# A change to a kernel

A Trainium2 kernel in raw Bass. Each change is traced through the code before it is run; then its result is given, and at the end why.

## The inputs

The reference program's inputs, by name, type and shape:

~~~text
L0_attn_h: float32 [2, 2048, 256]
L0_attn_gamma: float32 [256]
L0_attn_beta: float32 [256]
L0_attn_Wq: float32 [256, 1024]
L0_attn_bq: float32 [1024]
L0_attn_Wk: float32 [256, 1024]
L0_attn_bk: float32 [1024]
L0_attn_Wv: float32 [256, 1024]
L0_attn_bv: float32 [1024]
L0_attn_Wo: float32 [1024, 256]
L0_attn_bo: float32 [256]
L0_ffn_w_gate: int32 [768, 256]
L0_ffn_w_up: int32 [768, 256]
L0_ffn_w_down: int32 [256, 768]
~~~

## The kernel

This version passes the check below. Parts that the changes do not touch are left out, as marked.

~~~python
from contextlib import ExitStack
import concourse.bass as bass
from concourse import mybir
ALU = mybir.AluOpType
ACT = mybir.ActivationFunctionType
AX = mybir.AxisListType
F32 = mybir.dt.float32
F32R = mybir.dt.float32r
BF16 = mybir.dt.bfloat16
I32 = mybir.dt.int32
P = 128
BATCH, SEQ, DM = 2, 2048, 256
HEADS, DK = 16, 64
HALF = DK // 2
HID = 768
PAIRS = HEADS // 2
TT = SEQ // P
KC = DM // P
MC = HID // P
QK = 2 * P
TG = 4
GROUPS = TT // TG
NB = 512
BLOCKS = SEQ // NB
OC = HEADS * DK // P
SCALE = DK ** -0.5
DEQ = 1.0 / 127.0
EPS = 1e-5
MASKED = -1e30
UNITS = [(b, j, max(0, j - 4 * b) * P) for b in range(BLOCKS) for j in range(4 * b + 4)]
NU = len(UNITS)
MUNITS = [(t, c, min(NB, (t + 1) * P - c * NB)) for t in range(TT) for c in range(t // 4 + 1)]
NM = len(MUNITS)
GU = 2
NG = NU // GU
AHEAD = 18
SLOTS = 5
CHUNKS = BATCH * GROUPS
HALF_TILES = TG // 2
TURNS = GROUPS * KC
EARLY = 4
STAT_TILES = [(TG * g, TG * (g + 1)) for g in range(GROUPS)] + [(TT, 2 * TT)]
def units_to(b):
    return sum(4 * a + 4 for a in range(b))
XUSE = {0: "R3", 1: "M1", 2: "R0", 3: "Q0", 4: "K0", 5: "M2", 6: "R1", 7: "Q1", 8: "K1", 9: "V0", 10: "Q2", 11: "M3",
        12: "R2", 13: "K2", 14: "V1", 15: "Q3", 16: "V2", 17: "K3", 18: "V3", 19: "M0"}
SUMMED = {g: int(x[1]) for g, x in XUSE.items() if x[0] == "R"}
TURN_M = {g: int(x[1]) for g, x in XUSE.items() if x[0] == "M"}
PIECE = {g: (int(x[1]), "QK".index(x[0])) for g, x in XUSE.items() if x[0] in "QK"}
V_GROUPS = [g for g, x in XUSE.items() if x[0] == "V"]
BACK_PLACES = {6: [(9, 0), (10, 1), (11, 1), (13, 1), (14, 0), (15, 1), (16, 0), (18, 0)],
               7: [(3, 1), (5, 1), (8, 1), (9, 0), (11, 1), (14, 0), (16, 0), (18, 0)]}
V_PIECES = {it: {} for it in range(2 * PAIRS)}
for it in range(4):
    V_PIECES[it] = {(g, 0): (TT + 4 * it + i, 4 * it + i) for i, g in enumerate(V_GROUPS)}
    V_PIECES[PAIRS + it] = {(g, 0): (3 * TT + 4 * it + i, 4 * it + i) for i, g in enumerate(V_GROUPS)}
for it, places in BACK_PLACES.items():
    V_PIECES[it] = {place: (2 * TT + 8 * (it - 6) + i, 8 * (it - 6) + i) for i, place in enumerate(places)}
WV_LOAD = {(0, 2): 2, (0, 5): 3, (5, 3): 4, (5, 6): 5, (8, 2): 6, (8, 5): 7}
WV_SPLIT = {(0, 4): 2, (0, 7): 3, (5, 5): 4, (5, 8): 5, (8, 4): 6, (8, 7): 7}
def v_stored_for(it, chunk):
    return 0 if it < 4 else TT * (it // 4 - 1) + 4 * (chunk + 1)
EVICTED = {(g + 1) % NG: blk for g, blk in SUMMED.items()}
M_COUNT = [1 if g in (1, 5, 11, 19) else 3 if g in (3, 8, 13, 15) else 2 for g in range(NG)]
FIRST_MAXIMA = [range(4, 8), range(8, 12), range(12, 15), range(15, 18), range(18, 21), range(21, 24), range(24, 27),
                range(27, 31), range(31, 34), range(34, 37), range(37, 40)]
BLOCK_ENDS = [(units_to(b + 1) - 1) // GU for b in range(BLOCKS)]
HN_SPLIT = {(6, 7): 0, (6, 11): 1, (6, 16): 2, (7, 1): 3}
HN_LOAD = {(6, 5): 0, (6, 9): 1, (6, 14): 2, (6, 18): 3}
FFN_SPLIT = {5: 0, 7: 1, 9: 2, 11: 3}
OUT_SPLIT = {g: range(g - 12, g - 11) for g in range(12, 20)}
def postln_block_kernel(nc, h, gamma, beta, wqkv, bqk, bv, wo, bo, wgate_t, wup_t, wdown_t,
                        cos, sin, ident, masks, attn, hn_far, v_far, out):
    h, out = h.rearrange("b s d -> (b s) d"), out.rearrange("b s d -> (b s) d")
    with ExitStack() as ctx:
        def sb(name, shape, dt):
            return ctx.enter_context(nc.sbuf_tensor(name, shape, dt))
        def sem(name):
            return ctx.enter_context(nc.semaphore(name))
        with nc.sbuf_tensor("o_first_hi", [P, OC * NB], F32R) as o_first_hi:
# ... lines 81 to 107 left out
        with ExitStack() as ctx_attn:
            def sba(name, shape, dt):
                return ctx_attn.enter_context(nc.sbuf_tensor(name, shape, dt))
            with nc.sbuf_tensor("hn_place", [P, 2, KC, SEQ], F32) as hn_place:
# ... lines 112 to 124 left out
            with nc.sbuf_tensor("qk1_place", [P, 2, KC, SEQ], F32) as qk1_place:
# ... lines 126 to 136 left out
        def split_sb(name, n):
            t = sb(name, [P, 2, n], F32R)
            return [t[:, 0, :], t[:, 1, :]]
# ... lines 140 to 144 left out
        with nc.sbuf_tensor("o_first_lo", [P, OC * NB], F32R) as o_first_lo:
# ... lines 146 to 162 left out
        with ExitStack() as ctx_ps:
            s_ps = ctx_ps.enter_context(nc.psum_tensor("s_ps", [P, 4, NB], F32))
            m_ps = ctx_ps.enter_context(nc.psum_tensor("m_ps", [P, 2, NB], F32))
            o_ps = ctx_ps.enter_context(nc.psum_tensor("o_ps", [P, NB], F32))
            x_ps = ctx_ps.enter_context(nc.psum_tensor("x_ps", [P, NB], F32))
# ... lines 168 to 170 left out
        gu_ps = ctx.enter_context(nc.psum_tensor("gu_ps", [P, 4, 512], F32))
        y_ps = ctx.enter_context(nc.psum_tensor("y_ps", [P, TG * DM], F32))[:, :]
        z_ps = ctx.enter_context(nc.psum_tensor("z_ps", [P, TG * DM], F32))[:, :]
# ... lines 174 to 258 left out
        FIRST, MIDDLE, SWITCH, LAST = "first", "middle", "switch", "last"
        def each_pair(engine, pair):
            kinds = {0: FIRST, PAIRS - 1: SWITCH, 2 * PAIRS - 1: LAST}
            for it in range(2 * PAIRS):
                pair(kinds.get(it, MIDDLE), it, it % 2, it % PAIRS, it // PAIRS)
        FINAL = 2 * PAIRS - 1
        def group_units(g):
            return range(GU * g, GU * g + GU)
        def group_maxima(kind, g):
            ns = range(AHEAD + sum(M_COUNT[:g]), AHEAD + sum(M_COUNT[:g + 1]))
            if kind is FIRST and ns[-1] < NM:
                return FIRST_MAXIMA[g]
            return ns if kind is not LAST or ns[-1] < NM else []
        block = ctx.enter_context(nc.Block())
        @block.sync
        def _(sp):
            def load_input(batch):
                for g in range(GROUPS):
                    r0 = batch * SEQ + g * TG * P
                    sp.dma_start(h_all[batch][:, TG * g:TG * (g + 1), :],
                                 h[r0:r0 + TG * P, :].rearrange("(t p) d -> p t d", p=P))\
                      .then_inc(h_in[batch * GROUPS + g], 16)
            def load_w(cols):
                for j in range(2):
                    sp.dma_start(w_raw[:, :, j, :],
                                 wqkv[j, :, bass.ds(cols, P)].rearrange("(k p) n -> p k n", p=P)).then_inc(w_in, 16)
            def load_b(pr, par):
                sp.dma_start(b_qk[:, par, :], bqk[pr:pr + 1, :, :].rearrange("a p j -> p (a j)")).then_inc(b_in, 16)
            def load_wv(n, dst):
                four, k = n // KC % 2, n % KC
                sp.dma_start(dst, wqkv[2, k * P:(k + 1) * P, four * NB:(four + 1) * NB]).then_inc(wv_in, 16)
            def load_v(it, c0, c1, done):
                here, cols = slice(TG * c0, TG * c1), slice(it % 4 * P, (it % 4 + 1) * P)
                sp.dma_start(v[it % 2][:, here, :], v_far[it // 4, here, :, cols].rearrange("t p n -> p t n"))\
                  .then_inc(done, 16)
            def store_v(it, place):
                if place in V_PIECES[it]:
                    n, t = V_PIECES[it][place]
                    sp.wait_ge(v_done, n + 1)
                    sp.dma_start(v_far[n // TT, t, :, :], v_part[:, :]).then_inc(v_stored, 16)
            def load_ffn(dst, src, k, done):
                sp.dma_start(dst.rearrange("p (k n) -> p k n", k=k),
                             src.rearrange("(k p) n -> p k n", p=P)).then_inc(done, 16)
            def load_o(rows):
                sp.dma_start(o_raw[:, :, :], attn[:, bass.ds(rows, NB)].rearrange("(k p) n -> p k n", p=P))\
                  .then_inc(o_in, 16)
            def load_h(rows):
                sp.dma_start(h_g.rearrange("p (t d) -> p t d", t=TG),
                             h[bass.ds(rows, TG * P), :].rearrange("(t p) d -> p t d", p=P)).then_inc(hg_in, 16)
            def store_out(rows):
                sp.dma_start(out[bass.ds(rows, TG * P), :].rearrange("(t p) d -> p t d", p=P),
                             out_g.rearrange("p (t d) -> p t d", t=TG)).then_inc(out_stored, 16)
            def swap_halves(n, c, a):
                done = ((n * BLOCKS + c) * 2 + (a + 1))
                sp.wait_ge(qk_raw, done)
                for p in range(0, P, HALF):
                    q = p + HALF if p % DK == 0 else p - HALF
                    sp.dma_start(rot[p:p + HALF, a, :], qr[q:q + HALF, a, :]).then_inc(rot_in[a][c % 2], 16)
            def store_attn(it, head_rows, batch, blk):
                done = (it * BLOCKS + (blk + 2))
                sp.wait_ge(normed, done)
                n0 = batch * SEQ + blk * NB
                sp.dma_start(attn[bass.ds(head_rows, P), n0:n0 + NB], o_sum[:, :]).then_inc(o_stored, 16)
            def pair(kind, it, par, pr, batch):
                rows = (pr * P)
                for g in range(NG):
# ... lines 325 to 331 left out
                    if g == 2 and kind is not LAST:
                        coming = 1 if kind is SWITCH else pr + 2
                        split, coming, cols = (it + 2), (coming), (coming * P)
                        sp.wait_ge(w_lo, split)
# ... lines 336 to 347 left out
                    if g == 2:
                        if v_stored_for(it, 3) > 0:
                            sp.wait_ge(v_stored, 16 * v_stored_for(it, 3))
                        load_v(it, 3, 4, v_in3)
                    if g == 1 and kind is not FIRST:
                        turn = isinstance(pr, int) and pr == 0
                        store_attn(it - 1, (PAIRS - 1) * P if turn else (pr * P - P), batch - turn, BLOCKS - 1)
                    if g == 1 and kind is not LAST:
                        sp.wait_ge(pv_done, max(it * NG, 1))
# ... lines 357 to 436 left out
        def _(pool):
            pool.wait_ge(primed, 1)
            def next_rows(t):
                nc.gpsimd.tensor_scalar(h_all[1][:, t, :], h_all[1][:, t, :], mv[:, TT + t, 0:1],
                                        rstd[:, TT + t:TT + t + 1], ALU.subtract, ALU.mult).then_inc(next_norm, 1)
            def pair(kind, it, par, pr, batch):
                for u in range(NU):
# ... lines 444 to 446 left out
                    pool.wait_ge(exped, it * NU + (u + 1))
                    if j <= 1 and (kind is not FIRST or blk >= 2):
                        pool.wait_ge(r_done, it * BLOCKS + (blk - 1))
                    for a in range(2):
# ... lines 451 to 457 left out
                        elif j == 1:
                            last = nc.gpsimd.tensor_tensor(sums, pt[:, (u - 1) % SLOTS, a, q0:NB], probs, ALU.add)
                            if a == 1:
                                last.then_inc(summed, 4 if blk > 0 else 3)
                        else:
                            pool.wait_ge(summed, it * (2 * NU) + (2 * u + a - 1))
                            nc.gpsimd.tensor_tensor(sums, sums, probs, ALU.add).then_inc(summed, 1)
            pool.wait_ge(a_rstd, len(STAT_TILES))
            for t in range(TT):
                next_rows(t)
            each_pair(pool, pair)
        @block.scalar
        def _(act):
            act.wait_ge(primed, 1)
            def root_input(n):
                t0, t1 = STAT_TILES[n]
                act.wait_ge(a_eps, n + 1)
                nc.scalar.activation(std[:, t0:t1], mv[:, t0:t1, 1], ACT.Sqrt).then_inc(a_std, 1)
            def weights(n, first=False):
                act.wait_ge(w_in, n * 32 + 32)
                if not first:
                    act.wait_ge(qk_proj, n * (2 * BLOCKS))
                nc.scalar.activation(w_hl[:, 0, :, :], w_raw[:, :, :, :].rearrange("p k j n -> p k (j n)"), ACT.Copy)\
                  .then_inc(w_hi, 1)
            def piece_hi(n, c, a, par):
                act.wait_ge(roped, n * (2 * BLOCKS) + (2 * c + a + 1))
                nc.scalar.activation(qk[par][:, a, NB * c:NB * (c + 1)], qc[:, c % 2, a, :], ACT.Copy)\
                  .then_inc(qk_hi, 1)
            def shifts(n, blk):
                act.wait_ge(m_turned, n * BLOCKS + (blk + 1))
                nc.scalar.activation(aux[:, :], x_ps[:, :], ACT.Copy).then_inc(aux_done, 1)
            def evict_o(n, blk):
                act.wait_ge(pv_done, n * NG + (BLOCK_ENDS[blk] + 1))
                act.wait_ge(o_stored, (n * BLOCKS + blk) * 16 + 16)
                nc.scalar.activation(o_sum[:, :], o_ps[:, :], ACT.Copy).then_inc(o_out, 1)
            def exp_unit(kind, it, u):
                blk, j, q0 = UNITS[u]
                if kind is not FIRST or u >= SLOTS:
                    act.wait_ge(pv_done, it * NG + ((u - SLOTS) // GU + 1))
                    act.wait_ge(summed, it * (2 * NU) + 2 * (u - SLOTS + 1))
                if kind is FIRST and u == 0:
                    act.wait_ge(a_turned, 2 * TURNS)
                act.wait_ge(scored, it * NU + (u + 1))
                two = 2 * (u % 2)
                nc.scalar.activation(pt[:, u % SLOTS, :, q0:NB], s_ps[:, two:two + 2, q0:NB], ACT.Exp, scale=SCALE)\
                  .then_inc(exped, 1)
            def split_wv(n, raw):
                if n >= KC:
                    act.wait_ge(v_proj, TT * (n // KC))
                act.wait_ge(wv_in, 16 * max(n + 1, KC))
                nc.scalar.activation(wv_hl[:, 0, n % KC, :], raw, ACT.Copy).then_inc(wv_hi, 1)
            def evict_v(n, bank, dst):
                act.wait_ge(v_proj, n + 1)
                nc.scalar.activation(dst, bank, ACT.Copy).then_inc(v_done, 1)
            def evict_v_first(c):
                for t in range(TG * c, TG * (c + 1)):
                    if t >= 4:
                        act.wait_ge(v_put[t % 4], 16 * (t // 4))
                    evict_v(t, v_bank[t % 2], v_parts[t % 4])
            def evict_v_piece(it, place):
                if place in V_PIECES[it]:
                    n = V_PIECES[it][place][0]
                    if n > TT:
                        act.wait_ge(v_stored, 16 * (n - TT))
                    evict_v(n, x_ps[:, :], v_part[:, :])
            def attn_hi(c, k, dst=o_t):
                act.wait_ge(o_in, c * 16 + 16)
                if dst is o_t:
                    act.wait_ge(y_done, c)
                nc.scalar.activation(dst[0][:, 512 * k:512 * (k + 1)], o_raw[:, k, :], ACT.Identity, bias=b_v[:, k:k + 1])\
                  .then_inc(c_hi, 1)
            def split_ffn(n):
                if n == 0:
                    act.wait_ge(wo_in, 16)
                else:
                    act.wait_ge(cw_in, 48)
                dst, raw = ((wo_hl, wo_raw), (wg_hl, wg_raw), (wu_hl, wu_raw), (wd_hl, wd_raw))[n]
                nc.scalar.activation(dst[0], raw, ACT.Copy).then_inc(cw_hi, 1)
            def pair(kind, it, par, pr, batch):
                for g in range(NG):
                    if g in EVICTED and (g != 1 or kind is not FIRST):
                        evict_o(it - 1 if g == 1 else it, EVICTED[g])
                    if g == 5 and kind is FIRST:
                        act.wait_ge(hn_stored, 16 * BLOCKS)
                    if g - 2 in PIECE and kind is not LAST:
# ... lines 543 to 546 left out
                    if g == 0 and kind is not LAST:
                        weights(it + 1)
                    if g in TURN_M and (g != NG - 1 or kind is not LAST):
                        shifts(it + 1 if g == NG - 1 else it, TURN_M[g])
                    evict_v_piece(it, (g, 0))
                    if (it, g) in WV_SPLIT:
# ... lines 553 to 562 left out
            def affine(i):
                g, k = i // KC, i % KC
                act.wait_ge(a_turned, i + 1)
                if i >= 2:
                    act.wait_ge(a_lo, i - 1)
                nc.scalar.activation(hn_f[i % 2], a_bank[i % 2], ACT.Identity,
                                     bias=bet[:, k:k + 1], scale=gam[:, k:k + 1]).then_inc(a_affine, 1)
                act.wait_ge(a_affine, i + 1)
                nc.scalar.activation(hn[:, 0, k, NB * g:NB * (g + 1)], hn_f[i % 2], ACT.Copy).then_inc(a_hi, 1)
            def next_affine(i):
                g, k = i // KC, i % KC
                act.wait_ge(a_turned, TURNS + i + 1)
                nc.scalar.activation(hn_next[:, k, NB * g:NB * (g + 1)], a_bank[i % 2], ACT.Identity,
                                     bias=bet[:, k:k + 1], scale=gam[:, k:k + 1]).then_inc(a_affine, 1)
            def next_hi(c, k):
                act.wait_ge(hn_in[c], 16)
                nc.scalar.activation(hn[:, 0, k, NB * c:NB * (c + 1)], hn_back[:, k, NB * c:NB * (c + 1)], ACT.Copy)\
                  .then_inc(a_hi, 1)
            def rounded(c):
                for a in range(2):
                    piece_hi(0, c, a, 0)
            root_input(0)
            root_input(1)
            weights(0, first=True)
            root_input(2)
            act.wait_ge(ln_in, 16 * 3)
            affine(0)
            affine(1)
            split_wv(0, wv_raw[:, :])
            split_wv(1, v_part[:, :])
            affine(2)
            affine(3)
            root_input(3)
            evict_v_first(0)
            affine(4)
            affine(5)
            evict_v_first(1)
            affine(6)
            affine(7)
            rounded(0)
            root_input(4)
            evict_v_first(2)
            rounded(1)
            evict_v_first(3)
            rounded(2)
            rounded(3)
            shifts(0, 0)
            for i in range(TURNS):
                next_affine(i)
            each_pair(act, pair)
            evict_o(FINAL, BLOCKS - 1)
            def root(n):
                act.wait_ge(ln_eps, n + 1)
                nc.scalar.activation(ln_dev[:, :], ln_mv[:, :, 1], ACT.Sqrt).then_inc(ln_std, 1)
            def x1_in(c, keep, kept_before=True):
                for k in range(KC):
                    act.wait_ge(x_turned, c * KC + (k + 1))
                    nc.scalar.activation(x1_t[0][:, 512 * k:512 * (k + 1)], gu_bank[2 + k], ACT.Copy).then_inc(x_hi, 1)
                if kept_before:
                    act.wait_ge(z_added, c)
                nc.scalar.activation(x1_keep[keep], x1_g, ACT.Copy).then_inc(x_kept, 1)
            def hidden(c, ahead):
                if ahead is not None:
                    for k in range(EARLY):
                        attn_hi(ahead, k)
                for m in range(MC + 1):
                    if m < MC:
                        act.wait_ge(gate_up, c * MC + (m + 1))
                        if m >= 2:
                            act.wait_ge(hid_done, c * MC + (m - 1))
                        nc.scalar.activation(silu_g[m % 2], gu_bank[2 - 2 * (m % 2)], ACT.Silu, scale=DEQ)\
                          .then_inc(silu_done, 1)
                    if m >= 1:
                        act.wait_ge(hid_done, c * MC + m)
                        nc.scalar.activation(hid_t[0][:, 512 * (m - 1):512 * m], hid_f[(m - 1) % 2], ACT.Copy)\
                          .then_inc(hid_hi, 1)
                    if ahead is not None and EARLY + m < OC:
                        attn_hi(ahead, EARLY + m)
            def cycle(c, par, ahead=None):
                hidden(c, ahead)
                x1_in(c + 1, 1 - par)
                root(c * 2 + 1)
                if ahead is not None:
                    root(c * 2 + 2)
            root(0)
            x1_in(0, 0, False)
            act.wait_ge(pv_done, 2 * PAIRS * NG)
            act.wait_ge(r_done, 2 * PAIRS * BLOCKS)
            act.wait_ge(o_stored, 16 * BLOCKS * 2 * PAIRS + 16)
            hidden(0, 1)
            root(1)
            for k in range(OC):
                attn_hi(2, k)
            x1_in(1, 1, False)
            root(2)
            with act.Fori(0, (CHUNKS - 4) // 2) as two:
                cycle(two * 2 + 1, 1, two * 2 + 3)
                cycle(two * 2 + 2, 0, two * 2 + 4)
            cycle(CHUNKS - 3, 1, CHUNKS - 1)
            cycle(CHUNKS - 2, 0)
            hidden(CHUNKS - 1, None)
            for n in range(2 * CHUNKS - 2, 2 * CHUNKS + 1):
                root(n)
        @block.vector
        def _(dve):
            nc.vector.memset(mz[:, :, :], 0.0).then_inc(normed, 1)
            nc.vector.memset(ones_f[:, :], 1.0).then_inc(o_stored, 16)
            nc.vector.memset(ones_r[:, :].bitcast(F32), 1.0).then_inc(out_stored, 16)
            nc.vector.memset(r_i[:, :], 0.0).then_inc(tile_done, 1)
            nc.vector.memset(pause[:, :], 0.0).then_inc(z_added, 1)
            nc.vector.memset(rstd[:, :], 0.0).then_inc(primed, 1)
            def input_stats(t):
                if t % TG == 0:
                    dve.wait_ge(h_in[t // TG], 16)
                nc.vector.bn_stats(stats[:, t, :], h_all[t // TT][:, t % TT, :]).then_inc(a_stats, 1)
            def input_var(n):
                t0, t1 = STAT_TILES[n]
                dve.wait_ge(a_stats, t1)
                nc.vector.memset(pause[:, :], 0.0).then_inc(a_aggr, 1)
                for t in range(t0, t1):
                    nc.vector.bn_aggr(mv[:, t, :], stats[:, t, :]).then_inc(a_aggr, 1)
                dve.wait_ge(a_aggr, t1 + n + 1)
                nc.vector.tensor_scalar(mv[:, t0:t1, 1], mv[:, t0:t1, 1], EPS, None, ALU.add).then_inc(a_eps, 1)
            def input_inv(n):
                t0, t1 = STAT_TILES[n]
                dve.wait_ge(a_std, n + 1)
                nc.vector.reciprocal(rstd[:, t0:t1], std[:, t0:t1]).then_inc(a_rstd, 1)
            def input_group(g):
                for t in range(TG * g, TG * (g + 1)):
                    input_stats(t)
                if g < GROUPS:
                    input_var(g)
            def input_rows(g):
                input_inv(g)
                dve.wait_ge(a_rstd, g + 1)
                for t in range(TG * g, TG * (g + 1)):
                    nc.vector.tensor_scalar(h_all[0][:, t, :], h_all[0][:, t, :], mv[:, t, 0:1], rstd[:, t:t + 1],
                                            ALU.subtract, ALU.mult).then_inc(a_norm, 1)
            def weights(n):
                dve.wait_ge(w_hi, n + 1)
                nc.vector.tensor_tensor(w_hl[:, 1, :, :], w_raw[:, :, :, :].rearrange("p k j n -> p k (j n)"),
                                        w_hl[:, 0, :, :].bitcast(F32), ALU.subtract).then_inc(w_lo, 1)
            def maximum(n, m):
                t, c, w = MUNITS[m]
                dve.wait_ge(m_scored, n * NM + (m + 1))
                parts = t // TG + 1
                dst = mc[:, t // TG, t % TG, :] if parts == 1 else mpart[:, t % 2, :, c]
                nc.vector.tensor_reduce(dst, m_ps[:, :, 0:w], AX.X, ALU.max, negate=True).then_inc(maxed, 1)
                if parts > 1 and c == parts - 1:
                    dve.wait_ge(maxed, n * NM + (m + 1))
                    nc.vector.tensor_reduce(mc[:, t // TG, t % TG, :], mpart[:, t % 2, :, 0:parts],
                                            AX.X, ALU.min).then_inc(m_rows, 1)
            def spread(n, blk, first=False):
                if blk == 0:
                    dve.wait_ge(maxed, n * NM + TG)
                else:
                    dve.wait_ge(m_rows, n * (TT - TG) + TG * blk)
                if not first:
                    dve.wait_ge(m_turned, n * BLOCKS + blk)
                nc.vector.tensor_copy(mz[:, :, :].rearrange("p t (a d) -> p t a d", a=2)[:, :, :, 0], mc[:, blk, :, :])\
                  .then_inc(mz_done, 1)
            def rest_wv(n, raw):
                dve.wait_ge(wv_hi, n + 1)
                nc.vector.tensor_tensor(wv_hl[:, 1, n % KC, :], raw, wv_hl[:, 0, n % KC, :].bitcast(F32),
                                        ALU.subtract).then_inc(wv_lo, 1)
            def products(n, c, a, par, i):
                if c == 0 and a == 0:
                    dve.wait_ge(b_in, n * 16 + 16)
                dve.wait_ge(qk_proj, n * (2 * BLOCKS) + (2 * c + a + 1))
                nc.vector.scalar_tensor_tensor(qr[:, a, :], qk_bank[i][a], b_qk[:, par, a:a + 1],
                                               sin_sb[:, NB * c:NB * (c + 1)], ALU.add, ALU.mult).then_inc(qk_raw, 1)
                if c >= 2 or i == 2:
                    dve.wait_ge(qk_lo, n * (2 * BLOCKS) + (2 * c + a - 3))
                nc.vector.scalar_tensor_tensor(qc[:, c % 2, a, :], qk_bank[i][a], b_qk[:, par, a:a + 1],
                                               cos_sb[:, NB * c:NB * (c + 1)], ALU.add, ALU.mult).then_inc(cos_done, 1)
            def turned_sum(n, c, a):
                i = 2 * c + a
                dve.wait_ge(rot_in[a][c % 2], n * (BLOCKS * 32) + 64 * (c // 2 + 1))
                dve.wait_ge(cos_done, n * (2 * BLOCKS) + (i + 1))
                nc.vector.tensor_tensor(qc[:, c % 2, a, :], qc[:, c % 2, a, :], rot[:, a, :], ALU.add).then_inc(roped, 1)
            def piece_lo(n, c, a, par):
                here = slice(NB * c, NB * (c + 1))
                dve.wait_ge(qk_hi, n * (2 * BLOCKS) + (2 * c + a + 1))
                nc.vector.tensor_tensor(qk[par][:, 2 + a, here], qc[:, c % 2, a, :], qk[par][:, a, here].bitcast(F32),
                                        ALU.subtract).then_inc(qk_lo, 1)
            def turn_sums(n, blk):
                dve.wait_ge(r_done, n * BLOCKS + (blk + 1))
                dve.wait_ge(normed, n * BLOCKS + (blk + 1))
                nc.vector.transpose(r_t[:, :], x_ps[:, :]).then_inc(r_turned, 1)
            def invert(n, blk):
                dve.wait_ge(r_turned, n * BLOCKS + (blk + 1))
                nc.vector.reciprocal(r_i[:, :], r_t[:, :].rearrange("p (c i) -> p c i", i=32)[:, :, 0])\
                  .then_inc(r_inv, 1)
                dve.wait_ge(r_inv, n * BLOCKS + (blk + 1))
                nc.vector.transpose(r_t[:, :], r_i[:, :].unsqueeze(2).broadcast_to([P, NB // 32, 32])).then_inc(r_back, 1)
            def divide(n, blk):
                dve.wait_ge(r_back, n * BLOCKS + (blk + 1))
                dve.wait_ge(o_out, n * BLOCKS + (blk + 1))
                nc.vector.tensor_tensor(o_sum[:, :], o_sum[:, :], r_t[:, :], ALU.mult).then_inc(normed, 1)
            def attn_lo(c, k, dst=o_t):
                here = slice(512 * k, 512 * (k + 1))
                dve.wait_ge(c_hi, c * OC + (k + 1))
                nc.vector.scalar_tensor_tensor(dst[1][:, here], o_raw[:, k, :], b_v[:, k:k + 1],
                                               dst[0][:, here].bitcast(F32), ALU.add, ALU.subtract)\
                  .then_inc(c_lo, 1)
            def split_ffn(n):
                dst, raw = ((wo_hl, wo_raw), (wg_hl, wg_raw), (wu_hl, wu_raw), (wd_hl, wd_raw))[n]
                dve.wait_ge(cw_hi, n + 1)
                nc.vector.tensor_tensor(dst[1], raw, dst[0].bitcast(F32), ALU.subtract).then_inc(cw_lo, 1)
            def pair(kind, it, par, pr, batch):
                for g in range(NG):
                    turns = g in TURN_M and (g != NG - 1 or kind is not LAST)
                    if turns and kind is not FIRST:
                        spread(it + 1 if g == NG - 1 else it, TURN_M[g])
                    ended = EVICTED.get(g) if g != 1 or kind is not FIRST else None
                    if ended is not None:
                        turn_sums(it - 1 if g == 1 else it, ended)
                    if g - 1 in PIECE and kind is not LAST:
                        products(it + 1, *PIECE[g - 1], 1 - par, 2)
                    ms = group_maxima(kind, g)
                    late = 2 if kind is not FIRST else len(ms)
                    for m in ms[:late]:
                        maximum(it, m) if m < NM else maximum(it + 1, m - NM)
                    if turns and kind is FIRST:
                        spread(it + 1 if g == NG - 1 else it, TURN_M[g])
                    if g - 2 in PIECE and kind is not LAST:
                        piece_lo(it + 1, *PIECE[g - 2], 1 - par)
                    if g == 1 and kind is not LAST:
                        weights(it + 1)
                    if (it, g) in WV_SPLIT:
                        rest_wv(WV_SPLIT[it, g], wv_raw[:, :])
                    if (it, g) in HN_SPLIT:
                        for k in range(KC):
                            next_lo(HN_SPLIT[it, g], k)
                    if ended is not None:
                        invert(it - 1 if g == 1 else it, ended)
                        divide(it - 1 if g == 1 else it, ended)
                    if g - 1 in PIECE and kind is not LAST:
                        turned_sum(it + 1, *PIECE[g - 1])
                    for m in ms[late:]:
                        maximum(it, m) if m < NM else maximum(it + 1, m - NM)
                    if g in FFN_SPLIT and kind is LAST:
                        split_ffn(FFN_SPLIT[g])
                    if g in OUT_SPLIT and kind is LAST:
                        for k in OUT_SPLIT[g]:
                            attn_lo(0, k, o_first)
            def rest(i):
                g, k = i // KC, i % KC
                dve.wait_ge(a_hi, i + 1)
                nc.vector.tensor_tensor(hn[:, 1, k, 512 * g:512 * (g + 1)], hn_f[i % 2],
                                        hn[:, 0, k, 512 * g:512 * (g + 1)].bitcast(F32), ALU.subtract)\
                  .then_inc(a_lo, 1)
            def next_lo(c, k):
                here = slice(NB * c, NB * (c + 1))
                dve.wait_ge(a_hi, TURNS + KC * c + (k + 1))
                nc.vector.tensor_tensor(hn[:, 1, k, here], hn_back[:, k, here], hn[:, 0, k, here].bitcast(F32),
                                        ALU.subtract).then_inc(a_lo, 1)
            def unturned(c):
                for a in range(2):
                    products(0, c, a, 0, c % 2)
            def turned(c):
                for a in range(2):
                    turned_sum(0, c, a)
            def remainders(c):
                for a in range(2):
                    piece_lo(0, c, a, 0)
            input_group(0)
            input_group(1)
            input_rows(0)
            weights(0)
            input_group(2)
            input_rows(1)
            rest(0)
            rest(1)
            rest_wv(0, wv_raw[:, :])
            rest_wv(1, v_part[:, :])
            input_group(3)
            input_rows(2)
            rest(2)
            rest(3)
            input_rows(3)
            dve.wait_ge(const_in, 16 * 6)
            unturned(0)
            input_group(GROUPS)
            input_group(GROUPS + 1)
            turned(0)
            rest(4)
            rest(5)
            unturned(1)
            input_group(GROUPS + 2)
            input_group(GROUPS + 3)
            input_var(GROUPS)
            turned(1)
            rest(6)
            rest(7)
            remainders(0)
            input_inv(GROUPS)
            unturned(2)
            for m in range(TG):
                maximum(0, m)
            turned(2)
            remainders(1)
            spread(0, 0, first=True)
            unturned(3)
            turned(3)
            remainders(2)
            remainders(3)
            each_pair(dve, pair)
            def norm(x, n, rows_done, before=None, tiles=range(TG)):
                before, count = n * (2 * TG + 1) if before is None else before, len(tiles)
                for t in tiles:
                    nc.vector.bn_stats(ln_stat[:, t, :], x[:, t * DM:(t + 1) * DM]).then_inc(ln_stats, 1)
                dve.wait_ge(ln_stats, before + count)
                nc.vector.memset(pause[:, :], 0.0).then_inc(ln_stats, 1)
                for t in tiles:
                    nc.vector.bn_aggr(ln_mv[:, t, :], ln_stat[:, t, :]).then_inc(ln_stats, 1)
                dve.wait_ge(ln_stats, before + (2 * count + 1))
                nc.vector.tensor_scalar(ln_mv[:, :, 1], ln_mv[:, :, 1], EPS, None, ALU.add).then_inc(ln_eps, 1)
                dve.wait_ge(ln_std, n + 1)
                nc.vector.reciprocal(ln_inv[:, :], ln_dev[:, :]).then_inc(ln_rstd, 1)
                dve.wait_ge(ln_rstd, n + 1)
                for t in tiles:
                    nc.vector.tensor_scalar(x[:, t * DM:(t + 1) * DM], x[:, t * DM:(t + 1) * DM],
                                            ln_mv[:, t, 0:1], ln_inv[:, t:t + 1],
                                            ALU.subtract, ALU.mult).then_inc(rows_done, 1)
            def add_residual(c, first=False):
                dve.wait_ge(hg_in, c * 16 + 16)
                dve.wait_ge(y_done, c + 1)
                if not first:
                    dve.wait_ge(x_kept, c)
                    dve.wait_ge(x_turned, c * KC)
                nc.vector.scalar_tensor_tensor(x1_g, h_g, 2.0, y_ps, ALU.mult, ALU.add).then_inc(x_added, 1)
            def first_norm(c, n):
                dve.wait_ge(x_added, c + 1)
                x3 = x1_g.rearrange("p (t d) -> p t d", t=TG)
                nc.vector.tensor_tensor(x3, x3, bo_sb[:, :].unsqueeze(1).broadcast_to([P, TG, DM]),
                                        ALU.add).then_inc(x_biased, 1)
                dve.wait_ge(x_biased, c + 1)
                norm(x1_g, n, ln_rows)
            def x1_lo(c):
                for k in range(KC):
                    dve.wait_ge(x_hi, c * KC + (k + 1))
                    nc.vector.tensor_tensor(x1_t[1][:, 512 * k:512 * (k + 1)], gu_bank[2 + k],
                                            x1_t[0][:, 512 * k:512 * (k + 1)].bitcast(F32), ALU.subtract)\
                      .then_inc(x_lo, 1)
            def hidden(c, ahead):
                if ahead is not None:
                    for k in range(EARLY):
                        attn_lo(ahead, k)
                for m in range(MC + 1):
                    if m < MC:
                        dve.wait_ge(silu_done, c * MC + (m + 1))
                        if m >= 2:
                            dve.wait_ge(hid_hi, c * MC + (m - 1))
                            dve.wait_ge(hid_lo, c * MC + (m - 1))
                        nc.vector.scalar_tensor_tensor(hid_f[m % 2], gu_bank[3 - 2 * (m % 2)], DEQ,
                                                       silu_g[m % 2], ALU.mult, ALU.mult).then_inc(hid_done, 1)
                    if m >= 1:
                        dve.wait_ge(hid_hi, c * MC + m)
                        nc.vector.tensor_tensor(hid_t[1][:, 512 * (m - 1):512 * m], hid_f[(m - 1) % 2],
                                                hid_t[0][:, 512 * (m - 1):512 * m].bitcast(F32), ALU.subtract)\
                          .then_inc(hid_lo, 1)
                    if ahead is not None and EARLY + m < OC:
                        attn_lo(ahead, EARLY + m)
            def second_norm(c, par, n):
                dve.wait_ge(z_done, c + 1)
                dve.wait_ge(x_kept, c + 1)
                dve.wait_ge(out_stored, c * 16 + 16)
                nc.vector.scalar_tensor_tensor(out_g, z_ps, DEQ, x1_keep[par], ALU.mult, ALU.add).then_inc(z_added, 1)
                dve.wait_ge(z_added, c + 2)
                norm(out_g, n, out_rows)
                dve.wait_ge(out_rows, c * TG + TG)
                nc.vector.memset(pause[:, :], 0.0).then_inc(tile_done, 1)
            def last_norm(half):
                c, before = CHUNKS - 1, (2 * CHUNKS - 1) * (2 * TG + 1)
                tiles = range(HALF_TILES * half, HALF_TILES * (half + 1))
                here = slice(tiles[0] * DM, (tiles[-1] + 1) * DM)
                dve.wait_ge(z_done, c + 1 + half)
                if half == 0:
                    dve.wait_ge(x_kept, c + 1)
                    dve.wait_ge(out_stored, c * 16 + 16)
                nc.vector.scalar_tensor_tensor(out_g[:, here], z_ps[:, here], DEQ, x1_keep[c % 2][:, here],
                                               ALU.mult, ALU.add).then_inc(z_added, 1)
                dve.wait_ge(z_added, c + 2 + half)
                norm(out_g, 2 * CHUNKS - 1 + half, out_rows, before + half * (2 * HALF_TILES + 1), tiles)
                dve.wait_ge(out_rows, c * TG + HALF_TILES * (half + 1))
                nc.vector.memset(pause[:, :], 0.0).then_inc(tile_done, 1)
            def cycle(c, par, ahead=None):
                hidden(c, ahead)
                x1_lo(c + 1)
                second_norm(c - 1, 1 - par, c * 2 + 1)
                if ahead is not None:
                    add_residual(c + 2)
                    first_norm(c + 2, c * 2 + 2)
            add_residual(0, True)
            first_norm(0, 0)
            turn_sums(FINAL, BLOCKS - 1)
            invert(FINAL, BLOCKS - 1)
            divide(FINAL, BLOCKS - 1)
            x1_lo(0)
            hidden(0, 1)
            add_residual(1)
            first_norm(1, 1)
            for k in range(OC):
                attn_lo(2, k)
            x1_lo(1)
            add_residual(2)
            first_norm(2, 2)
            with dve.Fori(0, (CHUNKS - 4) // 2) as two:
                cycle(two * 2 + 1, 1, two * 2 + 3)
                cycle(two * 2 + 2, 0, two * 2 + 4)
            cycle(CHUNKS - 3, 1, CHUNKS - 1)
            cycle(CHUNKS - 2, 0)
            hidden(CHUNKS - 1, None)
            second_norm(CHUNKS - 2, 0, 2 * CHUNKS - 2)
            last_norm(0)
            last_norm(1)
        @block.tensor
        def _(pe):
            def product(dst, lhs, rhs, first=True, last=True):
                nc.tensor.matmul(dst, lhs[0], rhs[0], start=first, stop=False)
                nc.tensor.matmul(dst, lhs[1], rhs[0], start=False, stop=False)
                return nc.tensor.matmul(dst, lhs[0], rhs[1], start=False, stop=last)
            halves = (slice(0, DK), slice(DK, P))
            def turn_input(i):
                batch, g, k = i // TURNS, i % TURNS // KC, i % KC
                if k == 0:
                    pe.wait_ge(next_norm if batch else a_norm, TG * (g + 1))
                if i >= 2:
                    pe.wait_ge(a_affine, i - 1)
                for j in range(TG):
                    last = nc.tensor.transpose(a_bank[i % 2][:, j * P:(j + 1) * P],
                                               h_all[batch][:, TG * g + j, k * P:(k + 1) * P], id_f[:, :])
                last.then_inc(a_turned, 1)
            def project(n, c, a, i):
                here = slice(NB * c, NB * (c + 1))
                if c == 0 and a == 0:
                    pe.wait_ge(w_lo, n + 1)
                for k in range(KC):
                    last = product(qk_bank[i][a], [w_hl[:, x, k, a * P:(a + 1) * P] for x in range(2)],
                                   [hn[:, x, k, here] for x in range(2)], first=(k == 0), last=(k == KC - 1))
                last.then_inc(qk_proj, 1)
            def project_v(n, t, bank):
                pe.wait_ge(wv_lo, KC * (n // TT + 1))
                here = slice(P * t, P * (t + 1))
                for k in range(KC):
                    last = product(bank, [hn[:, x, k, here] for x in range(2)], [wv_hl[:, x, k, :] for x in range(2)],
                                   first=(k == 0), last=(k == KC - 1))
                last.then_inc(v_proj, 1)
# ... lines 1012 to 1026 left out
            def scores(kind, it, par, u):
                blk, j, q0 = UNITS[u]
                if kind is not FIRST or u >= 2:
                    pe.wait_ge(exped, it * NU + (u - 1))
                if j == 0:
# ... lines 1032 to 1051 left out
            def turn_maxima(n, blk):
                pe.wait_ge(mz_done, n * BLOCKS + (blk + 1))
                for t in range(TG):
                    last = nc.tensor.transpose(x_ps[:, t * P:(t + 1) * P], mz[:, t, :], id_f[:, :])
                last.then_inc(m_turned, 1)
            def weigh(kind, it, par, g):
                for u in group_units(g):
# ... lines 1059 to 1061 left out
                    if j == 0:
                        if blk == 0:
                            pe.wait_ge(v_in, 16 * (it + 1))
                        if blk == BLOCKS - 1:
                            pe.wait_ge(v_in3, 16 * (it + 1))
                        if blk > 0 or kind is not FIRST:
                            pe.wait_ge(o_out, it * BLOCKS + blk)
                    for a, rows in enumerate(halves):
# ... lines 1070 to 1072 left out
            def sums(it, blk):
                pe.wait_ge(summed, it * (2 * NU) + 2 * units_to(blk + 1))
                for a, rows in enumerate(halves):
                    last = nc.tensor.matmul(x_ps[rows, :], ones_f[:, :], acc[:, blk % 2, a, :], start=True, stop=True)
                last.then_inc(r_done, 1)
            def pair(kind, it, par, pr, batch):
                nxt = kind is not LAST
                def shared_free(g, behind):
                    for place in range(2 * (NG * it + g) + behind - 1, -1, -1):
                        n, b, late = place // (2 * NG), place // 2 % NG, place % 2
                        if (b, late) in V_PIECES[n]:
                            pe.wait_ge(v_done, V_PIECES[n][b, late][0] + 1)
                            return
                        if late and b in SUMMED and (n, b) != (0, 0):
                            pe.wait_ge(r_turned, (n - 1 if b == 0 else n) * BLOCKS + (SUMMED[b] + 1))
                            return
                        if not late and b in PIECE and n < FINAL:
                            c, a = PIECE[b]
                            pe.wait_ge(cos_done, (n + 1) * (2 * BLOCKS) + (2 * c + a + 1))
                            return
                        if not late and b in TURN_M and (b < NG - 1 or n < FINAL):
                            pe.wait_ge(aux_done, (n + (b == NG - 1)) * BLOCKS + (TURN_M[b] + 1))
                            return
                    pe.wait_ge(aux_done, 1)
                def values_piece(g, behind):
                    if (g, behind) in V_PIECES[it]:
                        n, t = V_PIECES[it][g, behind]
                        if n >= 2 * TT:
                            pe.wait_ge(a_lo, TURNS + KC * (t // TG + 1))
                        shared_free(g, behind)
                        project_v(n, t, x_ps[:, :])
                for g in range(NG):
                    ms = group_maxima(kind, g)
                    us = group_units(g)
                    def some_maxima(which):
                        for m in which:
                            pe.wait_ge(maxed, it * NM + m)
                            maxima(it, par, m) if m < NM else maxima(it + 1, 1 - par, m - NM)
                    late = 2 if kind is not FIRST else len(ms)
                    some_maxima(ms[:1])
                    scores(kind, it, par, us[0])
                    scores(kind, it, par, us[1])
                    some_maxima(ms[1:late])
                    if g in TURN_M and (g != NG - 1 or nxt):
                        shared_free(g, 0)
                        turn_maxima(it + 1 if g == NG - 1 else it, TURN_M[g])
                    if g in PIECE and kind is SWITCH:
                        pe.wait_ge(a_lo, TURNS + KC * (PIECE[g][0] + 1))
# ... lines 1121 to 1123 left out
                    values_piece(g, 0)
                    some_maxima(ms[late:])
                    if g > 0:
                        weigh(kind, it, par, g - 1)
                    elif kind is not FIRST:
                        weigh(kind, it - 1, 1 - par, NG - 1)
                    if g in SUMMED and (g > 0 or kind is not FIRST):
                        shared_free(g, 1)
                        sums(it - 1 if g == 0 else it, SUMMED[g])
                    values_piece(g, 1)
            def project_chunk(c):
                pe.wait_ge(a_lo, 2 * (c + 1))
                if c >= 2:
                    pe.wait_ge(cos_done, 2 * (c - 1))
                for a in range(2):
                    project(0, c, a, c % 2)
                for t in range(TG * c, TG * (c + 1)):
                    if t >= 2:
                        pe.wait_ge(v_done, t - 1)
                    project_v(t, t, v_bank[t % 2])
# ... lines 1144 to 1169 left out
            def project_out(c, src=o_t):
                for t in range(TG):
                    for k in range(OC):
                        last = product(y_ps[:, t * DM:(t + 1) * DM],
                                       [x[:, 512 * k + t * P:512 * k + (t + 1) * P] for x in src],
                                       [x[:, k * DM:(k + 1) * DM] for x in wo_hl], first=(k == 0), last=(k == OC - 1))
                last.then_inc(y_done, 1)
            def turn_x1(c):
                pe.wait_ge(ln_rows, c * TG + TG)
                for k in range(KC):
                    for t in range(TG):
                        last = nc.tensor.transpose(gu_bank[2 + k][:, t * P:(t + 1) * P],
                                                   x1_g[:, t * DM + k * P:t * DM + (k + 1) * P], id_f[:, :])
                    last.then_inc(x_turned, 1)
            def ffn_up(c, first=False):
                pe.wait_ge(x_lo, c * KC + KC)
                for m in range(MC):
                    if not first or m >= 2:
                        pe.wait_ge(hid_done, c * MC + (m - 1))
                    for dst, w in ((gu_bank[2 - 2 * (m % 2)], wg_hl), (gu_bank[3 - 2 * (m % 2)], wu_hl)):
                        for k in range(KC):
                            last = product(dst, [x[:, k * HID + m * P:k * HID + (m + 1) * P] for x in w],
                                           [x[:, 512 * k:512 * (k + 1)] for x in x1_t],
                                           first=(k == 0), last=(k == KC - 1))
                    last.then_inc(gate_up, 1)
            def ffn_down(c, halves_done=False):
                pe.wait_ge(hid_lo, c * MC + MC)
                pe.wait_ge(z_added, c + 1)
                for t in range(TG):
                    for m in range(MC):
                        last = product(z_ps[:, t * DM:(t + 1) * DM],
                                       [x[:, 512 * m + t * P:512 * m + (t + 1) * P] for x in hid_t],
                                       [x[:, m * DM:(m + 1) * DM] for x in wd_hl], first=(m == 0), last=(m == MC - 1))
                    if t == TG - 1 or halves_done and t == HALF_TILES - 1:
                        last.then_inc(z_done, 1)
            def next_turn(c):
                pe.wait_ge(hid_done, c * MC + (MC - 1))
                turn_x1(c + 1)
            def next_out(c):
                pe.wait_ge(c_lo, c * OC + 3 * OC)
                pe.wait_ge(x_added, c + 2)
                project_out(c + 2)
            def cycle(c, ahead):
                ffn_up(c)
                next_turn(c)
                if ahead:
                    next_out(c)
                ffn_down(c)
            pe.wait_ge(maxed, 2 * PAIRS * NM)
            pe.wait_ge(c_lo, OC)
            project_out(0, o_first)
# ... lines 1221 to 1236 left out
_INS = ["h", "gamma", "beta", "wqkv", "bqk", "bv", "wo", "bo", "wgate_t", "wup_t", "wdown_t",
        "cos", "sin", "ident", "masks"]
def kernel(L0_attn_h, L0_attn_gamma, L0_attn_beta, L0_attn_Wq, L0_attn_bq, L0_attn_Wk, L0_attn_bk,
# ... lines 1240 to 1252 left out
    def with_first(a, n):
        return np.concatenate([a, a[..., :n]], axis=-1)
# ... lines 1255 to 1267 left out
    args = [nc.dram_tensor(f"in_{n}", arrays[n].shape, mybir.dt.from_np(arrays[n].dtype),
                           kind="ExternalInput").ap() for n in _INS]
    attn = nc.dram_tensor("attn", (HEADS * DK, BATCH * SEQ), F32, kind="Internal").ap()
    hn_far = nc.dram_tensor("hn_far", (P, KC, SEQ), F32, kind="Internal").ap()
    out = nc.dram_tensor("out", (BATCH, SEQ, DM), F32, kind="ExternalOutput").ap()
    v_far = nc.dram_tensor("v_far", (2 * PAIRS // 4, TT, P, NB), F32, kind="Internal").ap()
# ... lines 1274 to 1277 left out
~~~

## The check

Each version is built for the chip and then run in the instruction-level simulator with its race detector on. The run must end, and the outputs must be finite and agree with the reference within bounds. A version can fail by a data race, a semaphore race, a deadlock, NaN or inf, wrong values, a read of memory that it has not written, or a refusal by the build. The simulator fills memory that was never written with NaN and refuses most reads of bytes that still belong to an earlier tile.

## Change 1, to the kernel above

~~~diff
--- before.py
+++ after.py
@@ -777,11 +777,14 @@
                     ended = EVICTED.get(g) if g != 1 or kind is not FIRST else None
                     if ended is not None:
                         turn_sums(it - 1 if g == 1 else it, ended)
+                    ms = group_maxima(kind, g)
+                    late = 2 if kind is not FIRST else len(ms)
+                    early = 0 if kind is FIRST or (g - 1, 1) in V_PIECES[it] else 1
+                    for m in ms[:early]:
+                        maximum(it, m) if m < NM else maximum(it + 1, m - NM)
                     if g - 1 in PIECE and kind is not LAST:
                         products(it + 1, *PIECE[g - 1], 1 - par, 2)
-                    ms = group_maxima(kind, g)
-                    late = 2 if kind is not FIRST else len(ms)
-                    for m in ms[:late]:
+                    for m in ms[early:late]:
                         maximum(it, m) if m < NM else maximum(it + 1, m - NM)
                     if turns and kind is FIRST:
                         spread(it + 1 if g == NG - 1 else it, TURN_M[g])
~~~

### Trace

1. One hunk, in the vector engine's `pair`. `ms` and `late` are computed earlier. New `early` is 0 for `FIRST` or when `(g - 1, 1) in V_PIECES[it]`, else 1. `maximum` of `ms[:early]` now precedes `products(it + 1, *PIECE[g - 1], ...)`, and the second loop runs over `ms[early:late]`. Touched are `m_ps`, `mc`/`mpart`, `maxed`, `m_rows` against `x_ps`, `qr`, `qc`, `qk_raw`, `cos_done`. No shape or count changes.

2. Are all maxima still issued once, in order? `ms` is a range or `[]`, and both slice. With one entry, `ms[:1]` takes it and `ms[1:2]` is empty. With three (g=3, 8, 13, 15): one early, one before `late`, one after. `FIRST` gives early=0, the old order. The counts `n * NM + (m + 1)` still match.

3. Does the tensor engine reach `maxima` of `ms[0]` in group g without products of piece g-1? That is the deadlock question. The tail of tensor group G=g-1 after projection is `values_piece(G, 0)`, late maxima, `weigh(G-1)`, `sums`, `values_piece(G, 1)`; then group g opens with `some_maxima(ms[:1])`.

4. `values_piece(G, 1)`: `shared_free(G, 1)` looks back first at `(G, 0)`; for G in `PIECE` it waits `cos_done`, raised by products in vector group G+1. Late places are it=6: 10, 11, 13, 15 and it=7: 3, 5, 8, 11. For it=6, G=10, the tensor engine would need products before m_scored of group 11, which the early maximum would block. There `(10, 1)` is in `V_PIECES[6]`, so early=0. The same holds for 13, 15, 3 and 8. The guard closes exactly this cycle.

5. Could `values_piece(G, 0)` or `sums` do it? PIECE keys are 3, 4, 7, 8, 10, 13, 15, 17. Early V places are 9, 14, 16, 18 and SUMMED keys are 0, 2, 6, 12. All are disjoint from PIECE. `shared_free` in those groups looks back at most to the previous group's piece, whose products sit in vector group G; the early maximum there waits only on tensor maxima issued at the start of G.

6. Does `weigh(G-1)` depend on products of group G+1? For G=3, `weigh(2)` starts block 1 and waits `o_out` from `evict_o` in scalar group 3, which needs the store issued by sync at g=1. For G=7 and 13 the previous block was divided in vector groups 3 and 7. `v_in3` is loaded at sync g=2. The remaining weigh waits and the sync placement of `swap_halves` and block stores are partly left out; the printed dependencies all reach backwards.

7. Inside group g, take it=1, g=4: tensor issues ms[0]=26, scores, then waits `maxed` before 27; vector has retired 26 early, then runs products of Q0, then 27. Any projection or turn in group 4 comes after those two tensor maxima and may wait `cos_done`, which products can raise. At g=5, ms is [28]; `turn_maxima` waits `cos_done` of K0, raised after maximum 28, which tensor issued already. No cycle.

8. Maxima of the next pair: cumulative counts give m=40 at g=11, 44 (t=4) in g=13, 52 (t=8) in g=16, 54 (K2) in g=17. K1's `piece_lo` is in vector group 10, Q2's in 12, K2's in 15. Any `qk_lo` need is met in earlier groups, and `piece_lo` was already behind the early maxima.

9. Can the earlier maximum overwrite something being read? At g=5 `spread` reads `mc[:, 2]`, while m=28 is t=13, c=0, writing `mpart[:, 1, :, 0]`. At g=11 spread reads `mc[:, 3]`, while m=40 writes `mc[:, 0, 0]`. Disjoint. The row reduction keeps its own `dve.wait_ge(maxed, ...)`.

10. Do banks collide when products run later? `x_ps` reuse goes through `shared_free` with `cos_done`; the projection's guard line is left out, though its place is handled in `shared_free`. `m_ps` is rewritten only after `maxed`. `qr`, `rot` and `qc` keep the relative order of products, `turned_sum` and `piece_lo`, each with its own waits, so none borrows order from a maximum.

11. g=0 and `LAST`: at g=0 key (-1, 1) is absent and -1 is not in PIECE, so nothing swaps. `LAST` has no products. In `SWITCH`, `a_lo` waits need `next_lo` at (6,7), (6,11), (6,16), (7,1), all in groups before their use.

12. Weighing: the riskiest placement is the maximum before products when tensor awaits `cos_done` late in the previous group; `(g - 1, 1) in V_PIECES[it]` covers every such place. The residue is unseen sync and weigh lines. The forecast is a pass.

Verdict before the run: it passes the check (chance of passing: 90 in 100).

### Result

The version passed the check. It also gave the right result on a Trainium2 chip.

## Why change 1 passed

A near version deadlocked:

~~~text
DeadlockException: Deadlock detected!
simulate(): machine quiescent with 11 timeline(s) still parked — deadlock:
  Core 0: PE waits for DVE, DVE waits for PE.
  The program has branches, so an instruction said to be still to come may never run.
  Core 0: PE is stuck at I-18719 (EventSemaphore, just before kernel.py:985): cos_done (Sem137) is 60 and must be >= 61. DVE I-9818 (TensorScalarPtr, kernel.py:736) would add 1, but comes 2 instructions after I-9814, where DVE is stuck; 67 more instructions would add to it.
[cut]
~~~

From that version to this one:

~~~diff
--- before.py
+++ after.py
@@ -780,9 +780,10 @@
                     ms = group_maxima(kind, g)
                     late = 2 if kind is not FIRST else len(ms)
-                    for m in ms[:1]:
+                    early = 0 if kind is FIRST or (g - 1, 1) in V_PIECES[it] else 1
+                    for m in ms[:early]:
                         maximum(it, m) if m < NM else maximum(it + 1, m - NM)
                     if g - 1 in PIECE and kind is not LAST:
                         products(it + 1, *PIECE[g - 1], 1 - par, 2)
-                    for m in ms[1:late]:
+                    for m in ms[early:late]:
                         maximum(it, m) if m < NM else maximum(it + 1, m - NM)
                     if turns and kind is FIRST:
~~~

The easiest break is a swap in a vector group that follows a late values piece. In pair 6, the tensor engine ends group 10 with `values_piece(g, 1)`. Its `shared_free` looks back to Q2 at place (10, 0) and waits for `cos_done` of 7 * 8 + 5 = 61. Only the vector engine's `products` in group 11 raises it. If the first maximum of group 11 (index 40, the next pair's 0) comes before those products, it waits on `m_scored`, which the tensor engine raises only in its own group 11, after the blocked wait.

The near version did this with `for m in ms[:1]`. Its message says `cos_done` "is 60 and must be >= 61", with PE and DVE waiting for each other and the increment 2 instructions beyond DVE's stop. The message does not name DVE's semaphore; `m_scored` is likely.

Here `early` is 0 because `(10, 1)` is in `V_PIECES[6]`, so the products run first. The same test covers late places 13 and 15 of pair 6 and 3 and 8 of pair 7. Elsewhere the tensor engine reaches the next group's first maximum without needing those products. The rule comes from the code: both queues must meet the two handoffs in a compatible order. The `kind is FIRST` part also differs, but no run isolates it.

The trace in hindsight. The forecast was right, and for the real cause. Step 4 decided it: it named pair 6, place `(10, 1)`, the `cos_done` wait and the guard, which is where the near version stopped. Recounting the maxima (26, 28, 40, 44, 52, 54), the piece groups and the wait at 61 agrees with the code. Step 6 rested partly on left-out sync and weigh lines, and step 10 on the left-out projection guard; the pass settles those doubts for this version in the simulator. The chip run gave the right result, which shows no harm there in that run. The near version stopped at `(10, 1)` of pair 6, so no run shows the other four places with such a `cos_done` wait without the guard; the guard's test is also met after place 11 of pair 6 and places 5 and 11 of pair 7, where the look back meets a turn of maxima and waits for `aux_done`, but 5 and 11 are not in PIECE, so no products follow there and the order does not change.

To carry over. When a wait on another engine is moved ahead of work that raises a semaphore, check whether that engine can still be waiting for this semaphore at the tail of its previous group, and compare every such place with the guard.
